# A change to a kernel

A Trainium2 kernel in raw Bass. Each change is traced through the code before it is run; then its result is given, and at the end why.

## The inputs

The reference program's inputs, by name, type and shape:

~~~text
x: float32 [16, 64, 128]
ctx_1024: float32 [16, 64, 128]
L0_xattn_igate_w: float32 [4, 384]
L0_xattn_igate_b: float32 [4]
L0_xattn_fgate_w: float32 [4, 384]
L0_xattn_fgate_b: float32 [4]
L0_xattn_out_w: float32 [128]
L0_ffn_input_ids: int32 [2, 64]
L0_ffn_gate_w: float32 [16, 128]
L0_ffn_gate_b: float32 [16]
L0_ffn_w13: float32 [16, 128, 128]
L0_ffn_w2: float32 [16, 128, 64]
L0_ffn_w13_s: float32 [128, 128]
L0_ffn_w2_s: float32 [128, 64]
L1_xattn_W_q: float32 [128, 128]
L1_xattn_b_q: float32 [128]
L1_xattn_W_k: float32 [128, 128]
L1_xattn_b_k: float32 [128]
L1_xattn_W_v: float32 [128, 128]
L1_xattn_b_v: float32 [128]
L1_xattn_W_o: float32 [128, 128]
L1_xattn_b_o: float32 [128]
L1_ffn_router_w: float32 [8, 128]
L1_ffn_w1: float32 [8, 512, 128]
L1_ffn_w2: float32 [8, 128, 512]
~~~

## The kernel

This version passes the check below. Parts that the changes do not touch are left out, as marked.

~~~python
import math
from contextlib import ExitStack
import concourse.bass as bass
from concourse import mybir
ALU = mybir.AluOpType
ACT = mybir.ActivationFunctionType
# ... lines 7 to 12 stand in the diff
S = 64
NB = 16
NT = NB * S // P
G = 2
TG = NT // G
N = TG * P
# ... lines 19 to 21 left out
H1, D1 = 16, 8
X0, TOP0 = 16, 4
PAIRS = X0 // 2 + 1
X1 = 8
FC = 4
XS = 256.0
HS = 16.0
# ... lines 29 to 31 left out
Q4 = NB * S // 4
LN_EPS = 1e-5
# ... lines 34 to 39 stand in the diff
                  ("out_w", 128), ("bv", 128), ("bo", 128), ("gate_b", 16), ("gate_w", 16), ("router_w", 8)):
    PACK[_name] = (_at, _at + _w)
    _at += _w
PACK_W = _at
def build_program(nc, x, ctx_t, ctx_v, pack, rows, w_first, w_second, qkvo, causal, ident_h, ident_b, sel_first, sel_second, out):
    with ExitStack() as stack:
        def sb(name, shape, dt=F32):
# ... lines 47 to 52 stand in the diff
        xr = sb("xr", [P, NT, E])
        ctxT = sb("ctxT", [P, NB * S])
        pk = sb("pk", [P, PACK_W])
        rw = sb("rw", [P, 2 * NQ + H0 * P])
        wq = sb("wq", [P, 4, E])
        cz = sb("cz", [P, S], BF16)
        idh = sb("idh", [P, P], F16)
# ... lines 60 to 64 left out
        ident = pc("ident")
# ... lines 66 to 68 left out
        def shared(name, width):
            arena = sb(name, [P, width])
            at = [0, 0, 0, 0]
            def take(life, shape, dt=F32):
                cols = 1
                for n in shape[1:]:
                    cols *= n
                cols = cols * (2 if dt == F16 else 4) // 4
                a = arena[0:shape[0], at[life]:at[life] + cols]
                at[life] += cols
                assert at[life] <= width, (name, at)
                if dt == F16:
                    a = a.bitcast(F16)
                if len(shape) > 2:
                    dims = " ".join(f"d{i}" for i in range(len(shape) - 1))
# ... lines 84 to 90 stand in the diff
        ve = sb("ve", [P, NT])
        rstd = sb("rstd", [P, NT])
        minus_half = sb("minus_half", [P, 16])
        xn = sb("xn", [P, NT, E])
# ... lines 95 to 124 left out
        khi = xhi = sb("xhi", [P, NB * S], F16)
        klo = xlo = sb("xlo", [P, NB * S], F16)
        kS = sb("kS", [P, 4, NB * S], F16)
        kM = sb("kM", [P, H1, NB * S], F16)
        wqr = sb("wqr", [P, 4, P])
# ... lines 130 to 137 stand in the diff
        plo = work(2, [P, 2, H1 * S], F16)
        pT = work(2, [P, 2, 2, H1 * S], F16)
        v1hi = sb("v1hi", [P, NB, 8, 18], F16)
        v1lo = sb("v1lo", [P, NB, 8, 18], F16)
        log_ps = sb("log_ps", [P, 1])
        idle = sb("idle", [P, N], F16)
        rs1 = sb("rs1", [P, H1])
        rs1b = sb("rs1b", [P, H1])
# ... lines 146 to 162 stand in the diff
        hlo = work(1, [P, 2, N], F16)
# ... lines 164 to 169 stand in the diff
            rdiff gates z_ready az_ready ez_ready ln_ready c_ready cmax_ready cm_ready en_ready
            cbc stT sttok_ready dpre dexp s0 cmat_ready cTp cT_ready o0 hsq_ready h_var h_ln h_rstd vmean_ready v0_ready v1_copied v1_biased bvs_ready
            fill_chain stat_chain row_chain head_chain route_chain
            logits lexp comb_zero comb_ready combTp combT_ready xhi_ready xlo_ready
# ... lines 174 to 180 stand in the diff
        def chain(eng, own):
            count = [0]
            def link(ins):
                count[0] += 1
                ins.then_inc(own, 1)
                eng.wait_ge(own, count[0])
            return link
# ... lines 188 to 196 stand in the diff
            return ps[:, 4 * g:4 * g + 2, 0:2 * 132].rearrange("p b (th c) -> p b th c", c=33)
# ... lines 198 to 201 left out
        def up_bank(n):
            return bank((3, 2, 0, 1)[n % 4])
        def sum_bank(q):
# ... lines 205 to 214 stand in the diff
            return slice(g * TG, (g + 1) * TG)
        @block.sync
        def _(sp):
            sp.dma_start(xr[:, gt(0), :], x_v[:, gt(0), :]).then_inc(in_x[0], 16)
            sp.dma_start(pk[:], pack).then_inc(s["in_pack"], 16)
            sp.dma_start(ctxT[:], ctx_t).then_inc(s["in_ctx"], 16)
            sp.dma_start(wq[:], qkvo).then_inc(s["in_qkvo"], 16)
            sp.dma_start(v0[:], ctx_v).then_inc(s["in_v"], 16)
            sp.dma_start(sel0[:], sel_first).then_inc(s["in_sel"], 16)
            for j in range(2):
                sp.dma_start(raw[:, j, 0:3 * P], w_first[j, :, :]).then_inc(raw_ready[j], 16)
            sp.wait_ge(s["khi_ready"], 1)
            sp.wait_ge(s["klo_ready"], 1)
# ... lines 228 to 231 left out
            with sp.Fori(1, PAIRS // 2) as i:
                for p in range(2):
                    sp.wait_ge(s["wsp_ready"], i * 4 + 2 * (p - 1))
# ... lines 235 to 250 stand in the diff
            def rsqrt(l, g):
                pool.wait_ge(s["var_ready"], l * G + g + 1)
                pool.tensor_tensor(rstd[:, gt(g)], ve[:, gt(g)], minus_half[:, 0:TG], ALU.pow).then_inc(s["rstd_ready"], 1)
            def key_mask(h):
                pool.tensor_scalar(kM[:, h, :], kS[:, h // 4, :], pc("headmask")[:, h % 4:h % 4 + 1], 1.0, ALU.mult, ALU.mult)\
                    .then_inc(s["kM_ready"], 1)
# ... lines 257 to 259 left out
            pool.memset(combt[:, :, :, X0:X0 + 1], XS).then_inc(s["comb_zero"], 1)
# ... lines 261 to 265 left out
            pool.wait_ge(s["xn_ready"], G)
            for h in range(H0):
                q = slice(h * D0, (h + 1) * D0)
                pool.tensor_scalar(ctxM[q, :, h, :], ctxT[q, :].rearrange("p (b s) -> p b s", s=S), D0 ** -0.5, 1.0,
                                   ALU.mult, ALU.mult).then_inc(s["ctxm_ready"], 1)
# ... lines 271 to 274 left out
            pool.tensor_tensor(v0g, v0g, vmean[:].unsqueeze(2).to_broadcast([P, NB * 4, D0]), ALU.subtract).then_inc(s["v0_ready"], 1)
            pool.wait_ge(s["kT_ready"], G)
            pool.tensor_scalar(khi[:], kT[:], 1.0, 1.0, ALU.mult, ALU.mult).then_inc(s["khi_ready"], 1)
            pool.wait_ge(s["khi_ready"], 1)
            pool.tensor_tensor(klo[:], kT[:], khi[:], ALU.subtract).then_inc(s["klo_ready"], 1)
            pool.wait_ge(s["klo_ready"], 1)
            def split_pair(j, p, arrivals):
                for q in range(2):
                    c = slice(0, 2 * P) if q == 0 else slice(2 * P, 3 * P)
                    n = 2 * j + q
                    pool.wait_ge(raw_ready[p], arrivals)
                    pool.wait_ge(s["wsp_ready"], n)
                    pool.tensor_scalar(raws[:, c], raw[:, p, c], XS, 1.0, ALU.mult, ALU.mult).then_inc(s["raws_ready"], 1)
                    pool.wait_ge((s["mm1"], s["mm2"])[q], reached(2 * j - 2))
                    pool.tensor_scalar(wsp[:, p, 0, c], raw[:, p, c], XS, 1.0, ALU.mult, ALU.mult).then_inc(s["wsp_hi"], 1)
                    pool.wait_ge(s["raws_ready"], n + 1)
# ... lines 291 to 296 stand in the diff
            split_pair(1, 1, 16)
            pool.wait_ge(s["v1hi_ready"], 1)
            pool.wait_ge(s["comb_ready"], G)
            pool.tensor_tensor(v1lo[:], v1[:], v1hi[:], ALU.subtract).then_inc(s["v1lo_ready"], 1)
            pool.wait_ge(s["in_qkvo"], 16)
            pool.wait_ge(s["kS_ready"], 16 * 16)
            for j in range(2, PAIRS):
# ... lines 304 to 306 left out
                if j == 7:
# ... lines 308 to 341 stand in the diff
            a.dma_start(rw[:], rows).then_inc(s["in_rows"], 16)
            a.dma_start(cz[:], causal).then_inc(s["in_cz"], 16)
            a.dma_start(idh[:], ident_h).then_inc(s["in_idh"], 16)
            a.dma_start(idb[:], ident_b).then_inc(s["in_idh"], 16)
            a.preload_act_table_set("natural_log_exp_and_others")
            def copy_xT(l, g, b):
                a.wait_ge(s["xnT_ready"], l * G + g + 1)
                a.activation(xT[:, tok(g)], bank(b), ACT.Copy).then_inc(s["xT_ready"], 1)
# ... lines 350 to 354 left out
            a.activation(lrow, lrow, ACT.Exp, scale=-1.0).then_inc(s["ez_ready"], 1)
            a.wait_ge(s["ez_ready"], 1)
            a.activation(lrow, lrow, ACT.Ln, bias=1.0).then_inc(s["ln_ready"], 1)
            for g in range(G):
                a.wait_ge(s["kproj"], g + 1)
                a.wait_ge(s["bqs_ready"], 1)
                a.activation(kT[:, tok(g)], bank(6 + g), ACT.Identity, bias=bks[:], scale=AS).then_inc(s["kT_ready"], 1)
            a.wait_ge(s["cm_ready"], 1)
            a.activation(enrow.rearrange("p (t f c) -> p t f c", t=TG, f=2),
                         nmrow.rearrange("p (t c) -> p t c", t=TG).unsqueeze(2).to_broadcast([P, TG, 2, S]), ACT.Exp, scale=-1.0).then_inc(s["en_ready"], 1)
# ... lines 365 to 367 left out
            for g in range(G):
                a.wait_ge(s["cTp"], g + 1)
                a.activation(cT[:, g, :], ps[:, 4 * g + 2:4 * g + 4, :], ACT.Copy).then_inc(s["cT_ready"], 1)
# ... lines 371 to 390 left out
            def split_x(l, k, g, b):
                copy_xT(l, g, b)
                a.wait_ge(s["kS_ready"], 16 * 16)
                a.activation(xhi[:, tok(g)], bank(b), ACT.Copy, scale=XS).then_inc(s["xhi_ready"], 1)
# ... lines 395 to 416 left out
            def silu_step(n, k):
                a.wait_ge(s["mm1"], n + 1)
                a.wait_ge(s["tmul"], reached(n - 1))
                a.activation(act[:, k, :], bank(k), ACT.Silu, scale=1 / (XS * XS)).then_inc(s["silu"], 1)
            def high_step(n, k):
                a.wait_ge(s["hmul"], n + 1)
                a.wait_ge(s["mm2"], reached(n - 1))
                a.activation(hhi[:, k, :], bank(4 + k), ACT.Copy).then_inc(s["hhi_r"], 1)
# ... lines 425 to 446 left out
            copy_xT(2, 1, 6)
            for jj in range(2):
                query_high(1, jj)
# ... lines 450 to 456 stand in the diff
                a.activation(phi[:, t % 2, :], prob[:, t % 2, :], ACT.Exp, bias=log_ps[:], scale=D1 ** -0.5 / (AS * AS))\
# ... lines 458 to 461 left out
            def gate_tanh(g):
                a.wait_ge(s["rdiff"], g + 1)
                a.activation(rt[:, g, 1, :, 0:X1], rt[:, g, 0, :, 0:X1], ACT.Tanh).then_inc(s["lexp"], 1)
            def copy_pT(t, part):
# ... lines 466 to 471 stand in the diff
                if i >= 4:
                    copy_oT(i - 4)
# ... lines 474 to 482 left out
            def gelu_step(n):
                a.wait_ge(s["mm1b"], n + 1)
                a.activation(up_bank(n), up_bank(n), ACT.Gelu, scale=1 / (XS * XS)).then_inc(s["gelu"], 1)
            def high1_step(n):
                a.wait_ge(s["gelu"], n + 1)
# ... lines 488 to 507 stand in the diff
            row = chain(v, s["row_chain"])
            head = chain(v, s["head_chain"])
            route = chain(v, s["route_chain"])
# ... lines 511 to 515 left out
            def ln_variance(l, g):
# ... lines 517 to 521 left out
                v.tensor_scalar(ve[:, gt(g)], mv[:, gt(g), 1], LN_EPS, None, ALU.add).then_inc(s["var_ready"], 1)
            def ln_apply(l, g):
                v.wait_ge(s["rstd_ready"], l * G + g + 1)
                if l:
                    v.wait_ge(s["xnT_ready"], l * G)
                for t in range(g * TG, (g + 1) * TG):
                    last = v.tensor_scalar(xn[:, t, :], xr[:, t, :], mv[:, t, 0:1], rstd[:, t:t + 1],
                                           ALU.subtract, ALU.mult)
                last.then_inc(s["xn_ready"], 1)
# ... lines 531 to 607 left out
            def low_x(l, k, g, b):
                v.wait_ge(s["xhi_ready"], k * G + g + 1)
                v.wait_ge(s["kS_ready"], 16 * 16)
                v.scalar_tensor_tensor(xlo[:, tok(g)], bank(b), XS, xhi[:, tok(g)], ALU.mult, ALU.subtract)\
                    .then_inc(s["xlo_ready"], 1)
# ... lines 613 to 700 left out
            def query_low(c, jj):
                v.wait_ge(s["qhi_ready"], 4 * c + 2 * jj + 2)
                for j in range(2 * jj, 2 * jj + 2):
                    q = qS[S:P, j, c * Q4:(c + 1) * Q4]
                    v.scalar_tensor_tensor(q, bank(qbank(c, jj))[S:P, (j % 2) * Q4:(j % 2 + 1) * Q4], bqs[S:P, j:j + 1], q,
                                           ALU.add, ALU.subtract).then_inc(s["qS_ready"], 1)
# ... lines 707 to 721 left out
            def divide(t):
# ... lines 723 to 727 left out
                last.then_inc(s["mul1"], 1)
            def negative_part(t):
                v.wait_ge(s["mul1"], t + 1)
                v.tensor_scalar(o1n[:], o1[:], 0.0, None, ALU.min).then_inc(s["min1"], 1)
            def numbers_only(t):
                v.wait_ge(s["min1"], t + 1)
                v.wait_ge(s["oTp"], reached(t - 1))
                v.scalar_tensor_tensor(o1c[:, t % 2, :], o1[:].rearrange("p h d -> p (h d)"), 0.0,
# ... lines 736 to 742 stand in the diff
                r = rt[:, g, :, :, 0:X1]
                lv = bank(logit_bank(1, g))[:, 0:TG * X0].rearrange("p (t x) -> p t x", x=X0)[:, :, 0:X1]
                route(v.tensor_copy(r[:, 2], lv))
                for t in range(TG):
                    last = v.max(top[:, g, t, :], r[:, 2, t, :])
                route(last)
                route(v.tensor_tensor(rsum[:, g, :].unsqueeze(2), top[:, g, :, 0:1], top[:, g, :, 1:2], ALU.add))
                v.scalar_tensor_tensor(r[:, 0], rsum[:, g, :].unsqueeze(2).to_broadcast([P, TG, X1]), -0.5, r[:, 2],
                                       ALU.mult, ALU.add).then_inc(s["rdiff"], 1)
            def route1_second(g):
                r = rt[:, g, :, :, 0:X1]
                route(v.memset(top[:, g, :, 2:], 3 * LOWEST))
                for t in range(TG):
                    last = v.match_replace(r[:, 3, t, :], top[:, g, t, :], r[:, 2, t, :], LOWEST)
# ... lines 757 to 766 stand in the diff
                    sums_of_weights(i - 3)
# ... lines 768 to 799 left out
            low_x(3, 1, 0, 2)
# ... lines 801 to 825 stand in the diff
                    invert_sums(t)
                    divide(t)
                if n in (1, 3):
# ... lines 829 to 850 stand in the diff
            def keep_warm(b, count):
                for _ in range(count):
                    mm(bank(b), idle[:, 0:P], idle[:], start=True, stop=True)
# ... lines 854 to 857 left out
            def transpose_norm(l, g, b):
                pe.wait_ge(s["xn_ready"], l * G + g + 1)
# ... lines 860 to 982 left out
            def down0(n, j, k, p, first, last):
# ... lines 984 to 986 left out
                for t in range(TG):
                    ts = slice(t * P, (t + 1) * P)
# ... lines 989 to 1033 left out
            def scores1(t):
# ... lines 1035 to 1041 left out
                last.then_inc(s["s1"], 1)
            def transpose_weights(t, part):
                pe.wait_ge(s["qS_ready"], 8)
                pe.wait_ge((s["phi_ready"], s["plo_ready"])[part], t + 1)
                pe.wait_ge(s["pT_ready"], reached(2 * t - 1 + part))
# ... lines 1047 to 1050 left out
            def weighted_values(t):
                pe.wait_ge(s["v1lo_ready"], 1)
                pe.wait_ge(s["pT_ready"], 2 * t + 2)
                if t == 5:
                    pe.wait_ge(s["ssub"], 7)
                elif t > 5:
                    pe.wait_ge(s["mul1"], 5 if t == 6 else 7)
                else:
                    pe.wait_ge(s["o1_ready"], reached(t))
                for c in range(8):
                    o = values_bank(t)[:, c * 36:(c + 1) * 36]
                    hi, lo = (pT[:, t % 2, part, c * P:(c + 1) * P] for part in range(2))
                    mm(o, hi, v1hi[:, 2 * t:2 * t + 2, c, :], start=True, stop=False)
                    mm(o, hi, v1lo[:, 2 * t:2 * t + 2, c, :], start=False, stop=False)
                    last = mm(o, lo, v1hi[:, 2 * t:2 * t + 2, c, :], start=False, stop=True)
# ... lines 1066 to 1101 stand in the diff
                if i == 0:
                    for jj in range(2):
# ... lines 1104 to 1116 left out
                if 4 <= i < NT - 1:
                    output_product(i - 4)
            transpose_weights(6, 0)
# ... lines 1120 to 1141 stand in the diff
                if n == 1:
# ... lines 1143 to 1162 stand in the diff
    import concourse.bacc as bacc
# ... lines 1164 to 1210 left out
    experts = [(w13[e], w2[e]) for e in range(X0)] + [(f["L0_ffn_w13_s"], f["L0_ffn_w2_s"])]
# ... lines 1212 to 1216 left out
    w_second = np.concatenate([f["L1_ffn_w1"].transpose(0, 2, 1),
# ... lines 1218 to 1240 left out
~~~

## The check

Each version is built for the chip and then run in the instruction-level simulator with its race detector on. The run must end, and the outputs must be finite and agree with the reference within bounds. A version can fail by a data race, a semaphore race, a deadlock, NaN or inf, wrong values, a read of memory that it has not written, or a refusal by the build. The simulator fills memory that was never written with NaN and refuses most reads of bytes that still belong to an earlier tile.

## Change 1, to the kernel above

~~~diff
--- before.py
+++ after.py
@@ -7,6 +7,7 @@
 F32 = mybir.dt.float32
 F16 = mybir.dt.float16
 BF16 = mybir.dt.bfloat16
+I32 = mybir.dt.int32
 AX_X = mybir.AxisListType.X
 P = 128
 E = 128
@@ -34,6 +35,11 @@
 NORM_EPS = 1e-8
 ROUTE_SCALE = 2.5
 LOWEST = -1e30
+SLOTS = 15
+ROW = 264
+DENSE = X1 * FC
+STEPS = DENSE + SLOTS
+FETCH = {DENSE - 2: 0, DENSE: 1, DENSE + 3: 2, DENSE + 7: 3}
 PACK = {}
 _at = 0
 for _name, _w in (("ident", 128), ("wg", 3 * 2 * 32), ("gb", 2), ("headmask", 4), ("bq", 4), ("bk", 1),
@@ -47,6 +53,8 @@
             return stack.enter_context(nc.sbuf_tensor(name, shape, dt))
         def sem(name):
             return stack.enter_context(nc.semaphore(name))
+        slots_x = nc.dram_tensor("slots_x", (SLOTS * P, ROW), F16, kind="Internal").ap()
+        slots_y = nc.dram_tensor("slots_y", (2 * N + SLOTS * P, E), F32, kind="Internal").ap()
         ps = stack.enter_context(nc.psum_tensor("ps", [P, 8, 512], F32))
         def bank(n):
             return ps[:, n, :]
@@ -84,7 +92,7 @@
                     a = a.rearrange(f"p ({dims}) -> p {dims}", **{f"d{i}": n for i, n in enumerate(shape[1:])})
                 return a
             return take
-        kept = shared("keys_or_scores", 10 * NB * S)
+        kept = shared("keys_or_scores", 8 * NB * S)
         work = shared("attention_or_experts", 8192)
         stats = sb("stats", [P, NT, 6])
         mv = sb("mv", [P, NT, 2])
@@ -130,8 +138,8 @@
         bks = sb("bks", [P, 1])
         v1 = sb("v1", [P, NB, 8, 18])
         bqs = sb("bqs", [P, 4])
+        weh = kept(1, [P, X1, 2 * N], F16)
         qS = kept(1, [P, 4, NB * S], F16)
-        we = kept(1, [P, X1, 2, 2 * N], F16)
         rmax = sb("rmax", [P, 2, H1])
         prob = work(2, [P, 2, H1 * S])
         phi = work(2, [P, 2, H1 * S], F16)
@@ -146,17 +154,26 @@
         o1 = sb("o1", [P, H1, D1])
         o1n = sb("o1n", [P, H1, D1])
         o1c = sb("o1c", [P, 2, E])
-        oT = sb("oT", [P, P])
+        oT = sb("oT", [P, 2, P])
         rt = sb("rt", [P, G, 6, TG, X0])
         top = sb("top", [P, G, TG, 8])
         rsum = sb("rsum", [P, G, TG])
         rrec = sb("rrec", [P, G, TG])
         combt = sb("combt", [P, G, TG, P], F16)
         combT = sb("combT", [P, G, N], F16)
-        gate1 = sb("gate1", [P, G, TG, X1])
+        gate1 = sb("gate1", [P, TG, X1])
+        gate2 = sb("gate2", [P, 2, TG])
+        tri = sb("tri", [P, 2, P], F16)
+        steps = sb("steps", [P, 4])
+        tile_no = sb("tile_no", [P, 16])
+        ones_x = sb("ones_x", [P, X1])
+        mask = sb("mask", [P, (TG + 1) * X1], F16)
+        place_i = sb("place_i", [P, TG, 2], I32)
+        owner_i = sb("owner_i", [P, 16], I32)
         raw = sb("raw", [P, 2, 2 * N])
         raws = kT
         wsp = sb("wsp", [P, 2, 2, 3 * P], F16)
+        wel = sb("wel", [P, X1, 2 * N], F16)
         act = work(1, [P, 2, N])
         gu = work(1, [P, 2, N])
         hhi = work(1, [P, 2, N], F16)
@@ -164,6 +181,14 @@
         work(3, [P, 6144])
         ehi = work(3, [P, 4, N], F16)
         elo = work(3, [P, 4, N], F16)
+        kept_m = kM[:].rearrange("p h c -> p (h c)")
+        _a, _b, _c = TG * 2 * ROW, SLOTS * 2 * P, SLOTS * 2 * E
+        xrow = kept_m[:, 0:_a].rearrange("p (t k c) -> p t k c", t=TG, k=2)
+        xsT = kept_m[:, _a:_a + _b].rearrange("p (n k c) -> p n k c", n=SLOTS, k=2)
+        yrow = kept_m[:, _a + _b:_a + _b + _c].bitcast(F32).rearrange("p (n c) -> p n c", n=SLOTS)
+        yback = kept_m[:, _a + _b + _c:_a + _b + _c + 16 * E].bitcast(F32).rearrange("p (k t c) -> p k t c", k=2, t=TG)
+        xslot = kS[:].rearrange("p j c -> p (j c)")[:, 0:SLOTS * ROW].rearrange("p (n c) -> p n c", n=SLOTS)
+        sorted_ = combt[:].rearrange("p g t c -> p (g t c)").bitcast(F32)[:, 0:256]
         names = """in_pack in_ctx in_rows in_v in_cz in_qkvo in_idh in_sel out_done
             ones_set idle_set var_ready rstd_ready xn_ready xnT_ready xT_ready
             wgc_ready ctxm_zero ctxm_ready kproj kT_ready khi_ready klo_ready kS_ready kM_ready kM_late wqr_ready vproj v1_zero v1hi_ready v1lo_ready bqs_ready
@@ -174,7 +199,9 @@
             raws_ready wsp_hi wsp_ready
             mm1 silu cbp tmul hmul hhi_r hlo_r mm2
             qproj qhi_ready qS_ready s1 smax ssub phi_ready sexp plo_ready pTp pT_ready av den1 rec1 mul1 min1 o1_ready oTp oT_ready oproj x_att bn3
-            raws1_ready wsp1_hi wsp1_ready mm1b gelu hhi1 hlo1 mm2b gate1_ready yacc""".split()
+            raws1_ready wsp1_hi wsp1_ready mm1b gelu hhi1 hlo1 mm2b gate1_ready yacc
+            consts_ready spare_ready in_fill homes_ready rows_hi rows_ready mask_ready rank_ready place_ready owner_ready sent
+            xsTp xsT_ready y_ready y_sent summed""".split()
         s = {n: sem(n) for n in names}
         def reached(count):
             return max(count, 0) if type(count) is int else count
@@ -188,9 +215,12 @@
         in_x = [sem(f"in_x{g}") for g in range(G)]
         raw_ready = [sem(f"raw_ready{p}") for p in range(2)]
         raw1_ready = [sem(f"raw1_ready{p}") for p in range(2)]
+        in_slots = [sem(f"in_slots{b}") for b in range(4)]
+        in_back = [sem(f"in_back{t}") for t in range(TG)]
         block = stack.enter_context(nc.Block())
         x_v = x.rearrange("(t p) e -> p t e", p=P)
         out_v = out.rearrange("(t p) e -> p t e", p=P)
+        back_v = slots_y[0:2 * N, :].rearrange("(k t p) c -> p k t c", k=2, p=P)
         def qbank(c, jj):
             return (4, 5, 2, 3)[2 * c + jj] if c < 2 else 7
         def head_outputs(g):
@@ -205,10 +235,16 @@
             return bank(4 + 2 * (q % 2))
         def values_bank(t):
             return bank(0 if t == 5 else 6)
-        def output_bank(t):
-            return bank(5 if t == 6 else 7)
-        def step(n):
-            return n // FC, n // FC // X1, n // FC % X1, n % FC
+        def turned(t):
+            b, c = (5, 0) if t == 7 else (7, P if t == 6 else 0)
+            return bank(b)[:, c:c + P]
+        def projected(t):
+            b, c = (5, P) if t == 7 else (7, 3 * P if t == 6 else 2 * P if t == 5 else P)
+            return bank(b)[:, c:c + P]
+        def batch(b):
+            return range(4 * b, min(4 * b + 4, SLOTS))
+        def rank_at():
+            return bank(7)[:, 256:256 + (TG + 1) * X1]
         def tok(g):
             return slice(g * N, (g + 1) * N)
         def gt(g):
@@ -235,16 +271,28 @@
                     sp.dma_start(raw[:, p, 0:3 * P], w_first[bass.ds(i * 2 + p, 1), :, :]).then_inc(raw_ready[p], 16)
             sp.wait_ge(s["wsp_ready"], 2 * (PAIRS - 2))
             sp.dma_start(raw[:, 0, 0:3 * P], w_first[PAIRS - 1, :, :]).then_inc(raw_ready[0], 16)
-            sp.wait_ge(s["wsp_ready"], 2 * PAIRS)
             for e in range(2):
-                sp.dma_start(raw[:, e, :], w_second[e, :, :]).then_inc(raw1_ready[e], 16)
+                sp.wait_ge(s["wsp_ready"], 2 * (PAIRS - 1 + e))
+                sp.dma_start(raw[:, 1 - e, :], w_second[e, :, :]).then_inc(raw1_ready[1 - e], 16)
+            sp.wait_ge(s["spare_ready"], 1)
+            sp.dma_start(slots_x.rearrange("(n p) c -> p n c", p=P), xslot).then_inc(s["in_fill"], 16)
             for e in range(2, X1):
                 sp.wait_ge(s["wsp1_ready"], 2 * e - 2)
-                sp.dma_start(raw[:, e % 2, :], w_second[e, :, :]).then_inc(raw1_ready[e % 2], 16)
-            for g in range(G):
-                sp.wait_ge(s["yacc"], X1 * (g + 1))
-                sp.dma_start(out_v[:, gt(g), :], xr[:, gt(g), :]).then_inc(s["out_done"], 16)
-            sp.wait_ge(s["out_done"], 16 * G)
+                sp.dma_start(raw[:, 1 - e % 2, :], w_second[e, :, :]).then_inc(raw1_ready[1 - e % 2], 16)
+            sp.wait_ge(s["sent"], 16 * 2 * TG)
+            for b in range(4):
+                n = batch(b)
+                sp.dma_start(xslot[:, n.start:n.stop, :],
+                             slots_x.rearrange("(n p) c -> p n c", p=P)[:, n.start:n.stop, :]).then_inc(in_slots[b], 16)
+            sp.wait_ge(s["yacc"], X1)
+            sp.dma_start(out_v[:, gt(0), :], xr[:, gt(0), :]).then_inc(s["out_done"], 16)
+            sp.wait_ge(s["y_sent"], 16 * SLOTS)
+            for t in (0, 2):
+                sp.dma_start(yback[:, :, t, :], back_v[:, :, t, :]).then_inc(in_back[t], 16)
+            for t in range(TG):
+                sp.wait_ge(s["summed"], t + 1)
+                sp.dma_start(out_v[:, TG + t, :], xr[:, TG + t, :]).then_inc(s["out_done"], 16)
+            sp.wait_ge(s["out_done"], 16 * (1 + TG))
         @block.gpsimd
         def _(pool):
             fill = chain(pool, s["fill_chain"])
@@ -291,6 +339,14 @@
                     pool.wait_ge(s["wsp_hi"], n + 1)
                     pool.tensor_tensor(wsp[:, p, 1, c], raws[:, c], wsp[:, p, 0, c], ALU.subtract).then_inc(s["wsp_ready"], 1)
             split_pair(0, 0, 16)
+            pool.iota(steps[:], [[P, 4]], base=0, channel_multiplier=0, allow_small_or_imprecise_dtypes=True)
+            pool.iota(tile_no[:], [[1, 16]], base=0, channel_multiplier=0, allow_small_or_imprecise_dtypes=True)
+            below = rt[:, 0].rearrange("p i t x -> p (i t x)")[:, 0:P]
+            fill(pool.iota(below, [[1, P]], base=0, channel_multiplier=-1, allow_small_or_imprecise_dtypes=True))
+            pool.memset(ones_x[:], 1.0)
+            pool.memset(mask[:], 0.0)
+            pool.memset(tri[:, 1, :], 1.0)
+            pool.tensor_scalar(tri[:, 0, :], below, 0.0, 1.0, ALU.is_ge, ALU.mult).then_inc(s["consts_ready"], 1)
             for g in range(G):
                 rsqrt(1, g)
             pool.wait_ge(s["xn_ready"], 2 * G)
@@ -308,34 +364,58 @@
                     pool.tensor_scalar(wqr[:].rearrange("p j (r f) -> p j r f", f=32),
                                        wq[:, 0, :].rearrange("p (j f) -> p j f", f=32).unsqueeze(2).to_broadcast([P, 4, 4, 32]),
                                        AS, 1.0, ALU.mult, ALU.mult).then_inc(s["wqr_ready"], 1)
-            for g in range(G):
-                rsqrt(2, g)
-            def split_expert(e, p, arrivals, parts=(0, 1)):
-                pool.wait_ge(raw1_ready[p], arrivals)
+            pool.wait_ge(s["kM_late"], H1 - 5)
+            pool.wait_ge(s["kM_ready"], 5)
+            pool.iota(xslot[:, :, 2 * P:ROW].bitcast(I32), [[P, SLOTS], [0, 4]], base=2 * N, channel_multiplier=1)\
+                .then_inc(s["spare_ready"], 1)
+            def split_expert(e, parts=(0, 1)):
+                p = 1 - e % 2
+                pool.wait_ge(raw1_ready[p], 16 * (e // 2 + 1))
                 for q in parts:
                     c = slice(q * N, (q + 1) * N)
                     n = 2 * e + q
                     pool.wait_ge(s["wsp1_ready"], n)
                     pool.tensor_scalar(raws[:, c], raw[:, p, c], XS, 1.0, ALU.mult, ALU.mult).then_inc(s["raws1_ready"], 1)
-                    pool.tensor_scalar(we[:, e, 0, c], raw[:, p, c], XS, 1.0, ALU.mult, ALU.mult).then_inc(s["wsp1_hi"], 1)
+                    pool.tensor_scalar(weh[:, e, c], raw[:, p, c], XS, 1.0, ALU.mult, ALU.mult).then_inc(s["wsp1_hi"], 1)
                     pool.wait_ge(s["raws1_ready"], n + 1)
                     pool.wait_ge(s["wsp1_hi"], n + 1)
-                    pool.tensor_tensor(we[:, e, 1, c], raws[:, c], we[:, e, 0, c], ALU.subtract).then_inc(s["wsp1_ready"], 1)
+                    pool.tensor_tensor(wel[:, e, c], raws[:, c], weh[:, e, c], ALU.subtract).then_inc(s["wsp1_ready"], 1)
+            split_expert(0)
+            split_expert(1, (0,))
+            for g in range(G):
+                rsqrt(2, g)
             pool.wait_ge(s["mm2"], 2 * PAIRS)
             pool.wait_ge(s["xn_ready"], 3 * G)
-            split_expert(0, 0, 16)
-            split_expert(1, 1, 16)
+            split_expert(1, (1,))
+            split_expert(2)
             for t in range(NT):
                 pool.wait_ge(s["sexp"], t + 1)
                 pool.wait_ge(s["pTp"], reached(2 * t - 2))
                 pool.tensor_tensor(plo[:, t % 2, :], prob[:, t % 2, :], phi[:, t % 2, :], ALU.subtract).then_inc(s["plo_ready"], 1)
-                if 1 <= t < 5:
-                    split_expert(2 + (t - 1) // 2, (t - 1) // 2, 16 * 2, parts=((t - 1) % 2,))
                 if t == NT - 2:
                     rsqrt(3, 0)
+            pool.iota(xrow[:, :, :, 2 * P:ROW].bitcast(I32), [[P, TG], [N, 2], [0, 4]], base=0, channel_multiplier=1)\
+                .then_inc(s["homes_ready"], 1)
+            pool.wait_ge(s["gate1_ready"], 1)
+            for e in range(3, 5):
+                split_expert(e)
             rsqrt(3, 1)
-            for e in range(4, X1):
-                split_expert(e, e % 2, 16 * (e // 2 + 1))
+            for e in range(5, X1):
+                split_expert(e)
+            pool.wait_ge(s["in_fill"], 16)
+            pool.wait_ge(s["homes_ready"], 1)
+            pool.wait_ge(s["rows_hi"], 1)
+            pool.wait_ge(s["rows_ready"], 1)
+            pool.wait_ge(s["place_ready"], 1)
+            for t in range(TG):
+                for k in range(2):
+                    pool.indirect_dma_start(slots_x, bass.IndirectOffsetOnAxis(place_i[:, t, k:k + 1], 0),
+                                            xrow[:, t, k, :], None).then_inc(s["sent"], 16)
+            for n in range(SLOTS):
+                pool.wait_ge(in_slots[n // 4], 16)
+                pool.wait_ge(s["y_ready"], n + 1)
+                pool.indirect_dma_start(slots_y, bass.IndirectOffsetOnAxis(xslot[:, n, 2 * P:2 * P + 2].bitcast(I32), 0),
+                                        yrow[:, n, :], None).then_inc(s["y_sent"], 16)
         @block.scalar
         def _(a):
             a.dma_start(xr[:, gt(1), :], x_v[:, gt(1), :]).then_inc(in_x[1], 16)
@@ -450,7 +530,7 @@
             def copy_oT(t):
                 a.wait_ge(s["oTp"], t + 1)
                 a.wait_ge(s["oproj"], reached(t))
-                a.activation(oT[:], output_bank(t)[:, 0:P], ACT.Copy).then_inc(s["oT_ready"], 1)
+                a.activation(oT[:, 0, :], turned(t), ACT.Copy).then_inc(s["oT_ready"], 1)
             def exp_scores(t):
                 a.wait_ge(s["ssub"], t + 1)
                 a.wait_ge(s["pTp"], reached(2 * t - 2))
@@ -466,6 +546,10 @@
                 a.wait_ge(s["pTp"], 2 * t + part + 1)
                 a.wait_ge(s["av"], reached(t - 1))
                 a.activation(pT[:, t % 2, part, :].bitcast(F32), bank(4 + part), ACT.Copy).then_inc(s["pT_ready"], 1)
+            def copy_two_oT():
+                a.wait_ge(s["oTp"], 7)
+                a.wait_ge(s["oproj"], 5)
+                a.activation(oT[:].rearrange("p i c -> p (i c)"), bank(7)[:, 0:2 * P], ACT.Copy).then_inc(s["oT_ready"], 2)
             for i in range(NT):
                 if i < 4:
                     query_high(2 + i // 2, i % 2)
@@ -488,20 +572,30 @@
                 a.wait_ge(s["mm2b"], reached(n - 3))
                 a.activation(ehi[:, n % 4, :], up_bank(n), ACT.Copy, scale=HS).then_inc(s["hhi1"], 1)
             gelu_step(0)
-            copy_pT(7, 0)
-            for n in range(G * X1 * FC):
-                if n + 1 < G * X1 * FC:
+            for n in range(STEPS):
+                if n + 1 < STEPS:
                     gelu_step(n + 1)
                 high1_step(n)
-                if n == 0:
+                if n < 2:
+                    copy_pT(7, n)
+                if n == 1:
                     gate_tanh(0)
-                    copy_pT(7, 1)
-                if n in (2, 4, 7):
-                    copy_oT({2: 5, 4: 6, 7: 7}[n])
-                if n == 15:
-                    split_x(3, 1, 1, 5)
-                if n == 19:
+                if n == 3:
+                    copy_two_oT()
+                if n == 5:
+                    copy_oT(7)
+                if n == 10:
+                    a.wait_ge(s["xn_ready"], 4 * G)
+                    a.wait_ge(s["s1"], NT)
+                    a.activation(xrow[:, :, :, 0:P], xn[:, gt(1), :].unsqueeze(2).to_broadcast([P, TG, 2, P]), ACT.Copy, scale=XS)\
+                        .then_inc(s["rows_hi"], 1)
+                if n == 12:
+                    copy_xT(3, 1, 5)
+                if n == 16:
                     gate_tanh(1)
+            a.wait_ge(s["y_sent"], 16 * SLOTS)
+            for t in (1, 3):
+                a.dma_start(yback[:, :, t, :], back_v[:, :, t, :]).then_inc(in_back[t], 16)
         @block.vector
         def _(v):
             stat = chain(v, s["stat_chain"])
@@ -736,7 +830,7 @@
                                        o1n[:].rearrange("p h d -> p (h d)"), ALU.max, ALU.add).then_inc(s["o1_ready"], 1)
             def add_attention(t):
                 v.wait_ge(s["oproj"], t + 1)
-                v.tensor_tensor(xr[:, t, :], xr[:, t, :], output_bank(t)[:, P:2 * P], ALU.add).then_inc(s["x_att"], 1)
+                v.tensor_tensor(xr[:, t, :], xr[:, t, :], projected(t), ALU.add).then_inc(s["x_att"], 1)
             def route1_first(g):
                 v.wait_ge(s["logits"], G + g + 1)
                 v.wait_ge(s["combTp"], G)
@@ -757,10 +851,58 @@
                 route(last)
                 route(v.tensor_scalar(r[:, 4], r[:, 3], LOWEST / 2, 0.5 / (XS * HS), ALU.is_lt, ALU.mult))
                 v.wait_ge(s["lexp"], G + g + 1)
-                v.scalar_tensor_tensor(gate1[:, g], r[:, 1], 1.0, r[:, 4], ALU.add, ALU.mult).then_inc(s["gate1_ready"], 1)
+                v.scalar_tensor_tensor(gate1[:], r[:, 1], 1.0, r[:, 4], ALU.add, ALU.mult).then_inc(s["gate1_ready"], 1)
             def x_stats(t):
                 v.wait_ge(s["x_att"], t + 1)
                 v.bn_stats(stats[:, t, :], xr[:, t, :]).then_inc(s["bn3"], 1)
+            def add_two():
+                v.wait_ge(s["oproj"], 7)
+                v.tensor_tensor(xr[:, 5:7, :], xr[:, 5:7, :], bank(7)[:, 2 * P:4 * P].rearrange("p (t e) -> p t e", e=E), ALU.add)\
+                    .then_inc(s["x_att"], 2)
+            def choose():
+                r = rt[:, 1, :, :, 0:X1]
+                route(v.memset(top[:, 1, :, 2:], 3 * LOWEST))
+                for t in range(TG):
+                    last = v.match_replace(r[:, 3, t, :], top[:, 1, t, :], r[:, 2, t, :], LOWEST)
+                route(last)
+                v.wait_ge(s["consts_ready"], 1)
+                v.tensor_scalar(mask[:, 0:TG * X1].rearrange("p (t x) -> p t x", x=X1), r[:, 3], LOWEST / 2, None, ALU.is_lt)\
+                    .then_inc(s["mask_ready"], 1)
+            mine = sorted_[:, 96:128].rearrange("p (t x) -> p t x", x=X1)
+            def place():
+                full = sorted_[:, 0:32].rearrange("p (x m) -> p x m", m=4)
+                tiles, ends, base = sorted_[:, 32:40], sorted_[:, 40:48], sorted_[:, 48:56]
+                slot = sorted_[:, 64:96].rearrange("p (t x) -> p t x", x=X1)
+                past = sorted_[:, 128:256].rearrange("p (n x) -> p n x", x=X1)
+                v.wait_ge(s["rank_ready"], 1)
+                rank, total = rank_at()[:, 0:TG * X1].rearrange("p (t x) -> p t x", x=X1), rank_at()[:, TG * X1:]
+                route(v.tensor_tensor(full, total.unsqueeze(2).to_broadcast([P, X1, 4]), steps[:].unsqueeze(1).to_broadcast([P, X1, 4]),
+                                      ALU.is_gt))
+                route(v.tensor_reduce(tiles, full, AX_X, ALU.add))
+                route(v.tensor_tensor_scan(ends, ones_x[:], tiles, 0.0, ALU.mult, ALU.add))
+                route(v.tensor_tensor(base, ends, tiles, ALU.subtract))
+                route(v.scalar_tensor_tensor(slot, base.unsqueeze(1).to_broadcast([P, TG, X1]), float(P), rank, ALU.mult, ALU.add))
+                v.wait_ge(s["mask_ready"], 1)
+                route(v.tensor_tensor(mine, slot, mask[:, 0:TG * X1].rearrange("p (t x) -> p t x", x=X1), ALU.mult))
+                for t in range(TG):
+                    last = v.max(top[:, 1, t, :], mine[:, t, :])
+                route(last)
+                v.tensor_scalar(place_i[:], top[:, 1, :, 0:2], -1.0, None, ALU.add).then_inc(s["place_ready"], 1)
+                route(v.tensor_tensor(past, ends.unsqueeze(1).to_broadcast([P, 16, X1]), tile_no[:].unsqueeze(2).to_broadcast([P, 16, X1]),
+                                      ALU.is_le))
+                own = rt[:, 1, 5, 0, :]
+                route(v.tensor_reduce(own, past, AX_X, ALU.add))
+                v.tensor_scalar(owner_i[:], own, X1 - 1.0, None, ALU.min).then_inc(s["owner_ready"], 1)
+            def place_gates():
+                r = rt[:, 1, :, :, 0:X1]
+                route(v.tensor_scalar(r[:, 4], r[:, 3], LOWEST / 2, 0.5 / (XS * HS), ALU.is_lt, ALU.mult))
+                v.wait_ge(s["lexp"], 2 * G)
+                route(v.scalar_tensor_tensor(r[:, 1], r[:, 1], 1.0, r[:, 4], ALU.add, ALU.mult))
+                route(v.tensor_tensor(r[:, 0], mine, top[:, 1, :, 0:1].to_broadcast([P, TG, X1]), ALU.is_equal))
+                route(v.tensor_tensor(r[:, 0], r[:, 0], r[:, 1], ALU.mult))
+                route(v.tensor_reduce(gate2[:, 0, :], r[:, 0], AX_X, ALU.add))
+                route(v.tensor_reduce(gate2[:, 1, :], r[:, 1], AX_X, ALU.add))
+                route(v.tensor_tensor(gate2[:, 1, :], gate2[:, 1, :], gate2[:, 0, :], ALU.subtract))
             for i in range(NT):
                 largest(i)
                 if i >= 3:
@@ -801,25 +943,33 @@
             route1_first(0)
             add_attention(4)
             x_stats(4)
-            route1_second(0)
             def low1_step(n):
                 v.wait_ge(s["hhi1"], n + 1)
                 v.wait_ge(s["mm2b"], reached(n - 3))
                 v.scalar_tensor_tensor(elo[:, n % 4, :], up_bank(n), HS, ehi[:, n % 4, :], ALU.mult, ALU.subtract)\
                     .then_inc(s["hlo1"], 1)
-            def add_expert(q):
-                g, e = q // X1, q % X1
-                v.wait_ge(s["mm2b"], FC * q + FC)
-                v.wait_ge(s["gate1_ready"], g + 1)
-                v.wait_ge(s["yacc"], q)
-                for t in range(TG):
-                    x_t = xr[:, g * TG + t, :]
-                    last = v.scalar_tensor_tensor(x_t, sum_bank(q)[:, t * P:(t + 1) * P], gate1[:, g, t, e:e + 1], x_t, ALU.mult, ALU.add)
+            def add_expert(e):
+                v.wait_ge(s["mm2b"], FC * e + FC)
+                v.wait_ge(s["gate1_ready"], 1)
+                v.wait_ge(s["yacc"], e)
+                for t in range(TG):
+                    last = v.scalar_tensor_tensor(xr[:, t, :], sum_bank(e)[:, t * P:(t + 1) * P], gate1[:, t, e:e + 1], xr[:, t, :],
+                                                  ALU.mult, ALU.add)
                 last.then_inc(s["yacc"], 1)
-            for n in range(G * X1 * FC):
+            def copy_slots(b):
+                n = batch(b)
+                v.wait_ge(s["xsTp"], b + 1)
+                v.tensor_copy(xsT[:, n.start:n.stop, :, :].rearrange("p n k c -> p (n k c)"), bank(5)[:, 0:len(n) * P].bitcast(F16))\
+                    .then_inc(s["xsT_ready"], 1)
+            def result_row(i):
+                v.wait_ge(s["mm2b"], DENSE + i + 1)
+                v.tensor_copy(yrow[:, i, :], sum_bank(i)[:, 0:P]).then_inc(s["y_ready"], 1)
+            for n in range(STEPS):
                 low1_step(n)
-                if n % FC == 0 and n:
+                if n % FC == 0 and 0 < n <= DENSE:
                     add_expert(n // FC - 1)
+                if n > DENSE:
+                    result_row(n - DENSE - 1)
                 if n in (0, 2):
                     t = 6 + n // 2
                     sums_of_weights(t)
@@ -829,22 +979,41 @@
                     t = 6 + n // 2
                     negative_part(t)
                     numbers_only(t)
-                if n in (4, 6, 9):
-                    t = {4: 5, 6: 6, 9: 7}[n]
-                    add_attention(t)
-                    x_stats(t)
-                if n == 9:
+                if n == 3:
+                    route1_second(0)
+                if n == 5:
+                    add_two()
+                    x_stats(5)
+                    x_stats(6)
+                if n == 7:
+                    add_attention(7)
+                    x_stats(7)
                     v.wait_ge(s["bn3"], NT)
                     ln_variance(3, 1)
+                if n == 9:
+                    ln_apply(3, 1)
                 if n == 11:
-                    ln_apply(3, 1)
+                    v.wait_ge(s["rows_hi"], 1)
+                    v.scalar_tensor_tensor(xrow[:, :, :, P:2 * P], xn[:, gt(1), :].unsqueeze(2).to_broadcast([P, TG, 2, P]), XS,
+                                           xrow[:, :, :, 0:P], ALU.mult, ALU.subtract).then_inc(s["rows_ready"], 1)
+                if n == 14:
+                    route1_first(1)
+                    choose()
                 if n == 17:
-                    low_x(3, 1, 1, 5)
-                if n == 18:
-                    route1_first(1)
-                if n == 21:
-                    route1_second(1)
-            add_expert(G * X1 - 1)
+                    place()
+                if n == 19:
+                    place_gates()
+                if n in FETCH:
+                    copy_slots(FETCH[n])
+            result_row(SLOTS - 1)
+            for t in range(TG):
+                v.wait_ge(in_back[t], 16)
+                for k in range(2):
+                    x_t = xr[:, TG + t, :]
+                    last = v.scalar_tensor_tensor(x_t, yback[:, k, t, :], gate2[:, k, t:t + 1], x_t, ALU.mult, ALU.add)
+                    if k == 0:
+                        route(last)
+                last.then_inc(s["summed"], 1)
         @block.tensor
         def _(pe):
             mm = pe.matmul
@@ -1066,36 +1235,87 @@
                 last.then_inc(s["av"], 1)
             def transpose_values(t):
                 pe.wait_ge(s["o1_ready"], t + 1)
-                if t == 6:
+                if t == 7:
                     pe.wait_ge(s["pT_ready"], 2 * NT)
                 else:
-                    pe.wait_ge(s["x_att"], 6 if t == 7 else t)
+                    pe.wait_ge(s["x_att"], min(t, 5))
                 pe.wait_ge(s["qS_ready"], 16)
-                pe.transpose(output_bank(t)[:, 0:P], o1c[:, t % 2, :], ident).then_inc(s["oTp"], 1)
+                pe.transpose(turned(t), o1c[:, t % 2, :], ident).then_inc(s["oTp"], 1)
             def output_product(t):
-                pe.wait_ge(s["oT_ready"], t + 1)
-                mm(output_bank(t)[:, P:2 * P], oT[:], wq[:, 3, :], start=True, stop=True).then_inc(s["oproj"], 1)
+                pe.wait_ge(s["oT_ready"], 7 if t == 5 else t + 1)
+                mm(projected(t), oT[:, 1 if t == 6 else 0, :], wq[:, 3, :], start=True, stop=True).then_inc(s["oproj"], 1)
             def up1(n):
-                q, g, e, c = step(n)
+                pe.wait_ge(s["hlo1"], reached(n - 3))
+                e, c = n // FC, n % FC
                 pe.wait_ge(s["wsp1_ready"], 2 * e + 1)
-                pe.wait_ge(s["hlo1"], reached(n - 3))
                 cs = slice(c * P, (c + 1) * P)
-                mm(up_bank(n), we[:, e, 0, cs], xhi[:, tok(g)], start=True, stop=False)
-                mm(up_bank(n), we[:, e, 0, cs], xlo[:, tok(g)], start=False, stop=False)
-                mm(up_bank(n), we[:, e, 1, cs], xhi[:, tok(g)], start=False, stop=True).then_inc(s["mm1b"], 1)
+                mm(up_bank(n), weh[:, e, cs], xhi[:, tok(0)], start=True, stop=False)
+                mm(up_bank(n), weh[:, e, cs], xlo[:, tok(0)], start=False, stop=False)
+                mm(up_bank(n), wel[:, e, cs], xhi[:, tok(0)], start=False, stop=True).then_inc(s["mm1b"], 1)
             def down1(n):
-                q, g, e, c = step(n)
+                e, c = n // FC, n % FC
                 cs = slice(N + c * P, N + (c + 1) * P)
                 pe.wait_ge(s["wsp1_ready"], 2 * e + 2)
                 pe.wait_ge(s["hlo1"], n + 1)
                 if c == 0:
-                    pe.wait_ge(s["yacc"], reached(q - 1))
+                    pe.wait_ge(s["yacc"], reached(e - 1))
                 for t in range(TG):
                     ts = slice(t * P, (t + 1) * P)
-                    o = sum_bank(q)[:, ts]
-                    mm(o, ehi[:, n % 4, ts], we[:, e, 0, cs], start=(c == 0 and t == 0), stop=False, skip_group_check=True)
-                    mm(o, ehi[:, n % 4, ts], we[:, e, 1, cs], start=False, stop=False, skip_group_check=True)
-                    last = mm(o, elo[:, n % 4, ts], we[:, e, 0, cs], start=False, stop=(c == FC - 1), skip_group_check=True)
+                    o = sum_bank(e)[:, ts]
+                    mm(o, ehi[:, n % 4, ts], weh[:, e, cs], start=(c == 0 and t == 0), stop=False, skip_group_check=True)
+                    mm(o, ehi[:, n % 4, ts], wel[:, e, cs], start=False, stop=False, skip_group_check=True)
+                    last = mm(o, elo[:, n % 4, ts], weh[:, e, cs], start=False, stop=(c == FC - 1), skip_group_check=True)
+                last.then_inc(s["mm2b"], 1)
+            def ranks():
+                pe.wait_ge(s["consts_ready"], 1)
+                pe.wait_ge(s["mask_ready"], 1)
+                o = rank_at()
+                mm(o, tri[:, 0, :], mask[:], start=True, stop=False, skip_group_check=True)
+                for t in range(1, TG):
+                    mm(o[:, t * X1:TG * X1], tri[:, 1, :], mask[:, 0:(TG - t) * X1], start=False, stop=False, skip_group_check=True)
+                for t in range(TG):
+                    last = mm(o[:, TG * X1:], tri[:, 1, :], mask[:, t * X1:(t + 1) * X1], start=False, stop=(t == TG - 1),
+                              skip_group_check=True)
+                last.then_inc(s["rank_ready"], 1)
+            def owners():
+                pe.wait_ge(s["owner_ready"], 1)
+                _, found = nc.values_load_multi_w_load_instructions(
+                    owner_i[0:1, 0:SLOTS], engines=(mybir.EngineType.PE,), min_val=0, max_val=X1 - 1,
+                    skip_runtime_bounds_check_because="VectorE clamps the count of experts that end before a slot to the last expert")
+                return found
+            def transpose_slots(b):
+                pe.wait_ge(in_slots[b], 16)
+                pe.wait_ge(s["xsT_ready"], b)
+                for i, n in enumerate(batch(b)):
+                    for k in range(2):
+                        c = (2 * i + k) * S
+                        last = pe.transpose(bank(5)[:, c:c + S].bitcast(F16), xslot[:, n, k * P:(k + 1) * P], idh[:])
+                last.then_inc(s["xsTp"], 1)
+            def of_expert(w, e, c):
+                return w[:, bass.ds(e, 1), c * P:(c + 1) * P].rearrange("p a m -> p (a m)")
+            def slot_up(i, e):
+                n = DENSE + i
+                pe.wait_ge(s["xsT_ready"], i // 4 + 1)
+                pe.wait_ge(s["hlo1"], n - 3)
+                for c in range(FC):
+                    o = up_bank(n)[:, c * P:(c + 1) * P]
+                    high, low = of_expert(weh, e, c), of_expert(wel, e, c)
+                    mm(o, high, xsT[:, i, 0, :], start=True, stop=False)
+                    mm(o, high, xsT[:, i, 1, :], start=False, stop=False)
+                    last = mm(o, low, xsT[:, i, 0, :], start=False, stop=True)
+                last.then_inc(s["mm1b"], 1)
+            def slot_down(i, e):
+                n = DENSE + i
+                pe.wait_ge(s["hlo1"], n + 1)
+                pe.wait_ge(s["yacc"], min(X1, 7 + i))
+                pe.wait_ge(s["y_ready"], reached(i - 1))
+                o = sum_bank(i)[:, 0:P]
+                for c in range(FC):
+                    cs = slice(c * P, (c + 1) * P)
+                    high, low = of_expert(weh, e, FC + c), of_expert(wel, e, FC + c)
+                    mm(o, ehi[:, n % 4, cs], high, start=(c == 0), stop=False, skip_group_check=True)
+                    mm(o, ehi[:, n % 4, cs], low, start=False, stop=False, skip_group_check=True)
+                    last = mm(o, elo[:, n % 4, cs], high, start=False, stop=(c == FC - 1), skip_group_check=True)
                 last.then_inc(s["mm2b"], 1)
             for i in range(NT):
                 scores1(i)
@@ -1120,22 +1340,23 @@
             weighted_values(5)
             transpose_weights(6, 1)
             pe.wait_ge(s["ssub"], NT)
-            keep_warm(3, 5)
+            keep_warm(3, 8)
             transpose_norm(3, 0, 2)
             transpose_values(4)
-            keep_warm(3, 2)
+            keep_warm(3, 3)
             router(3, 1, 0, X1, "router_w")
+            keep_warm(3, 3)
             pe.wait_ge(s["xlo_ready"], G + 1)
             pe.wait_ge(s["xhi_ready"], G + 1)
             up1(0)
+            up1(1)
+            pe.wait_ge(s["mul1"], 6)
+            up1(2)
             output_product(4)
             transpose_weights(7, 0)
             weighted_values(6)
-            up1(1)
             transpose_weights(7, 1)
-            pe.wait_ge(s["mul1"], 6)
-            up1(2)
-            for n in range(G * X1 * FC):
+            for n in range(STEPS):
                 if n == 0:
                     transpose_values(5)
                     pe.wait_ge(s["rdiff"], 1)
@@ -1143,20 +1364,37 @@
                     weighted_values(7)
                 if n == 2:
                     transpose_values(6)
-                if n in (3, 5, 8):
-                    output_product({3: 5, 5: 6, 8: 7}[n])
-                if n == 5:
+                if n == 4:
+                    output_product(5)
+                    output_product(6)
                     transpose_values(7)
-                if n == 13:
+                if n == 6:
+                    output_product(7)
+                if n == 11:
                     pe.wait_ge(s["x_att"], NT)
                     transpose_norm(3, 1, 5)
-                if n == 16:
+                if n == 13:
                     router(3, 1, 1, X1, "router_w")
-                if n == X1 * FC - 3:
-                    pe.wait_ge(s["xlo_ready"], 2 * G)
-                if n + 3 < G * X1 * FC:
-                    up1(n + 3)
-                down1(n)
+                if n == 15:
+                    ranks()
+                if n == 24:
+                    owner = owners()
+                if n in FETCH:
+                    transpose_slots(FETCH[n])
+                if n < DENSE:
+                    if n + 3 < DENSE:
+                        up1(n + 3)
+                    if n == DENSE - 1:
+                        slot_up(0, owner[0])
+                        slot_up(1, owner[1])
+                    down1(n)
+                    if n == DENSE - 1:
+                        slot_up(2, owner[2])
+                else:
+                    i = n - DENSE
+                    if i + 3 < SLOTS:
+                        slot_up(i + 3, owner[i + 3])
+                    slot_down(i, owner[i])
 def kernel(**inputs):
     import numpy as np
     import ml_dtypes
~~~

### Trace

1. The diff, in order.
- Constants: SLOTS=15, ROW=264, DENSE=32, STEPS=47, FETCH at 30, 32, 35, 39.
- DRAM `slots_x`, `slots_y`; `kept` cut from 10240 to 8192 columns; `weh` in `kept(1)` before `qS`; `wel` separate.
- `oT` doubled; `gate1`, `gate2`, `tri`, `mask`, `place_i`, `owner_i` and similar; views over `kM`, `kS`, `combt`.
- New semaphores; `turned`/`projected` in banks 7 and 5; `rank_at` in bank 7.
- SP: reordered expert loads, slot fill, fetch, return. Pool: iotas, earlier `split_expert`, scatters.
- ACT: the `copy_pT(7, ·)` calls move, plus `copy_two_oT` and row copies. DVE: `choose`, `place`, `place_gates`, slot results.
- PE: `ranks`, `owners`, slot matmuls, a reordered prologue and step schedule.

2. Sizes. N=512 and X1=8. `weh` is 8·1024 F16 = 4096 columns and `qS` is 2048, so `kept(1)` takes 6144 of 8192. Over `kM` (16384 elements): 2112 + 3840 + 3840 + 2048 = 11840. `xslot` takes 3960 of 4096, and `sorted_` 256 of 512 fp32. These fit. The total SBUF sum and life 0 of `kept` are in lines left out.

3. Does 15 slots suffice? There are 1024 assignments over 8 experts. The sum of ceil(c/128) is at most floor((1024 + 8·127)/128) = 15. `tri[:,0]` is 1 where j−p ≥ 0, giving an inclusive rank from 1. The loop over t adds earlier tiles, and `place_i` subtracts 1. Home ids are `P*t + N*k + p`, matching `back_v`. Spare ids start at 2N, run to 2N+1919 and stay in `slots_y`. Arithmetic holds.

4. Who writes `xslot` before the fill DMA? The iota writes the ids, the earlier `kS` copies write the rest, and SP waits `spare_ready`. Pool waits `in_fill` before scattering, and SP waits `sent` ≥ 128, the full total of 8 scatters. `y_sent` ≥ 240 is the full total of 15. Totals, not partial counts, so the sharing does no harm.

5. Raw buffers on SP. Expert 0 goes to `raw[1]` after `wsp_ready` ≥ 16 (pair 7 split). Expert 1 goes to `raw[0]` after 18. Expert e waits for 2e−2, which is expert e−2 complete. Those loads are ordered. `raws` is less clear: `split_expert(0)` writes `raws[:, 0:512]` with `wait_ge(wsp1_ready, 0)`, while the low part of n=17 read `raws[:, 256:384]` on the same Pool queue and 18 is not awaited there. Each core owns the same partitions in both instructions, so the Trainium skill's cross-core warning (GPSIMD Engine Reference) does not hit this write after read. Lines 304 to 306 are left out; this remains a doubt only.

6. PE prologue. `up1(1)` takes bank 2, last used by `transpose_norm(3, 0, 2)`. `xhi_ready` and `xlo_ready` ≥ 3 come first. `up1(2)` takes bank 0 after `mul1` ≥ 6, the division of `weighted_values(5)`. `up1(0)` uses bank 3, the warm-up bank. These close.

7. Who still reads bank 4 when the experts' sums start there? `sum_bank(0)` = `bank(4 + 2*(0 % 2))` = bank 4. `copy_pT(t, part)` reads `bank(4 + part)`, so `copy_pT(7, 0)` also reads bank 4, filled by `transpose_weights(7, 0)`.
Before the change, ACT ran `gelu_step(0)`, `copy_pT(7, 0)`, then the loop with `high1_step(0)`. The copy therefore preceded `hhi1`=1.
After it, ACT runs `gelu_step(0)`, `gelu_step(1)`, `high1_step(0)`, and then `if n < 2: copy_pT(7, n)`. `hhi1` reaches 1 before the copy is issued.

8. PE from there. After `transpose_weights(7, 0)` come `weighted_values(6)` (`pT_ready` ≥ 2·6+2 = 14) and `transpose_weights(7, 1)` (`reached(2*7 - 1 + 1)` = 14). `copy_pT(7, 0)` makes `pT_ready` 15, so neither covers it. At n=0: `transpose_values(5)` waits `o1_ready` ≥ 6, `x_att` ≥ 5, `qS_ready` ≥ 16; then `rdiff` ≥ 1; `up1(3)` waits `hlo1` ≥ 0 and `wsp1_ready` ≥ 1. Then `down1(0)` waits `wsp1_ready` ≥ 2, `hlo1` ≥ 1, `yacc` ≥ 0. It issues `mm(o, ehi..., start=(c == 0 and t == 0))` into bank 4.

9. Does any of these waits carry the copy indirectly? `hlo1`=1 comes from `low1_step(0)` on DVE after `hhi1` ≥ 1, which no longer follows the copy. `x_att` ≥ 5 is `add_attention(4)`, fed by `output_product(4)` and `copy_oT(4)`, both before the loop. `rdiff` and `o1_ready` 6 are also older. The first wait for 15 or 16 on `pT_ready` is `weighted_values(7)` at n=1, after `down1(0)`. So nothing orders ACT's read of bank 4 before PE's write. After `high1_step(0)`, ACT starts its 512-column copy just as DVE does the 512-column `low1_step(0)`, and PE follows directly. The Trainium skill's "PSUM — Partial Sum Buffer" says that a TensorE write and a ScalarE read of one bank and quadrant at once raise a collision, with wrong read data.

10. Part 1: `copy_pT(7, 1)` reads bank 5. Its next writer is `transpose_values(7)` at n=4, behind `wait_ge(pT_ready, 16)`. That one closes; only part 0 lost its cover.

11. Remaining places. `copy_two_oT` needs `oTp` ≥ 7 and `oproj` ≥ 5; PE supplies `transpose_values(6)` at n=2 and consumes at n=4, so no cycle. `ln_apply(3, 1)` at DVE n=9 needs Pool's `rsqrt(3, 1)`, which follows `gate1_ready` from DVE n=3 and experts 3 and 4, so no cycle. ACT's `rows_hi` waits `xn_ready` ≥ 8 and `s1` ≥ 8 before overwriting `kM`. Ranks use bank 7 after `mask_ready`.

12. Weighing. The `raws` reuse is a doubt. The bank 4 pair, `copy_pT(7, 0)` on ACT against `down1(0)` on PE, has no ordering edge in the printed waits and is met before any slot routing starts. The forecast is a data race on PSUM bank 4.

Verdict before the run: it fails with a data race (chance of passing: 7 in 100).

### Result

The version was refused by the build.

~~~text
AssertionError: scalar_tensor_tensor: in0 lowers to [[1024, 128], [128, 4], [0, 2], [1, 128]], which has 3 free dimensions of more than one element; the compiler back end takes at most two besides the partition dimension (contiguous dimensions merge: slice or rearrange the operand so that they do, or issue one scalar_tensor_tensor per outer index) (the compiler back end: "ScalarTensorTensor instruction requires 2D or 3D inputs")
  line 1476, in kernel: build_program(nc, out=out, **args)
  line 599, in build_program: @block.vector
  line 997, in _: v.scalar_tensor_tensor(xrow[:, :, :, P:2 * P], xn[:, gt(1), :].unsqueeze(2).to_broadcast([P, TG, 2, P]), XS,
~~~

## Trying a fix

VectorE's `rows_ready` call fails the build. `xn[:, gt(1), :].unsqueeze(2).to_broadcast([P, TG, 2, P])` gives in0 tile step 128 count 4, step 0 count 2, and step 1 count 128. The zero step cannot merge, so three free dimensions remain where two are allowed. The change added this call. `xrow` merges, because its tile step 528 is twice its copy step 264. One call per copy removes the broadcast, keeps both copies, and increments `rows_ready` on the second call. The other printed `scalar_tensor_tensor` operands have at most two.

Tracing stopped there, so the bank 4 race of steps 7 to 9 remained untested. PE needs `pT_ready` at 15 before `down1(0)`; a wait there keeps the new ACT order.

~~~diff
--- before.py
+++ after.py
@@ -995,6 +995,8 @@
                 if n == 11:
                     v.wait_ge(s["rows_hi"], 1)
-                    v.scalar_tensor_tensor(xrow[:, :, :, P:2 * P], xn[:, gt(1), :].unsqueeze(2).to_broadcast([P, TG, 2, P]), XS,
-                                           xrow[:, :, :, 0:P], ALU.mult, ALU.subtract).then_inc(s["rows_ready"], 1)
+                    for k in range(2):
+                        last = v.scalar_tensor_tensor(xrow[:, :, k, P:2 * P], xn[:, gt(1), :], XS,
+                                                      xrow[:, :, k, 0:P], ALU.mult, ALU.subtract)
+                    last.then_inc(s["rows_ready"], 1)
                 if n == 14:
                     route1_first(1)
@@ -1360,4 +1362,5 @@
                 if n == 0:
                     transpose_values(5)
+                    pe.wait_ge(s["pT_ready"], 2 * NT - 1)
                     pe.wait_ge(s["rdiff"], 1)
                 if n == 1:
~~~

Each call now has at most two free dimensions, and `rows_ready` still rises once. The wait for 15 closes no cycle: `copy_pT(7, 0)` needs `mm1b` at 2, `pTp` at 15 and `av` at 6, all issued by PE earlier. Later faults may still show, since the TensorE block was never built: register loads in `owners`, dynamic weight slices, the `raws` reuse, or life 0 of `kept` under the early `weh` writes. These leave the odds near even. Chance of passing: 56 in 100.

The patched version failed with a data race.

~~~text
RaceCondition: Single-core race (core 0)
WRITE(kT) without proper synchronization with prior op READ(kT) which is Pool instruction #89, but this WRITE is only synchronized with Pool instructions through #88.
Prior Instruction I-343 :  PL TensorTensor wait:S[wsp_hi]>=18 out=[dt.float16@wsp_set+640:[[1536, 128], [1, 128]]] in=[dt.float32@kT_set+256:[[1024, 128], [1, 128]], dt.float16@wsp_set+256:[[1536, 128], [1, 128]]] op=AluOpType.subtract  update:S[wsp_ready]++1
Current Instruction I-349 :  PL TensorScalarPtr wait:S[wsp1_ready]>=0 out=[dt.float32@kT_set:[[1024, 128], [1, 512]]] in=[dt.float32@raw_set+1024:[[2048, 128], [1, 512]], 256, 1] op0=AluOpType.mult reverse0=False op1=AluOpType.mult reverse1=False apply_transpose=False is_tensor_scalar_addr=False is_scalar_tensor_tensor=False is_tensor_tensor_scan=False negate_second_output=False  update:S[raws1_ready]++1
~~~

### A second try, on top of the first

The run shows that the first try removed the build refusal, and that a fault hidden behind it, step 5's doubt, is real. The message's prior I-343 is the low part of pair 8 (n=17): it reads `raws[:, 256:384]`, since `raws = kT`, and raises `wsp_ready` to 18. Current I-349 is `split_expert(0)`, writing `raws[:, 0:512]` after only `wsp1_ready` >= 0. Earlier, SP waited `wsp_ready` >= 18 before loading expert 0, so `raw1_ready` carried that read. The change lowered the wait to 16 for `raw[1]` and moved `split_expert(0)` ahead of Pool's wait for `mm2`, leaving Pool covered only through #88. Program order on Pool does not satisfy the check. Pool needs `wsp_ready` >= `2 * PAIRS` before expert 0. Waiting there keeps the early load; raising SP's wait would undo it. Later `raws` writes wait on `wsp1_ready` >= n.

~~~diff
--- before.py
+++ after.py
@@ -381,4 +381,5 @@
                     pool.wait_ge(s["wsp1_hi"], n + 1)
                     pool.tensor_tensor(wel[:, e, c], raws[:, c], weh[:, e, c], ALU.subtract).then_inc(s["wsp1_ready"], 1)
+            pool.wait_ge(s["wsp_ready"], 2 * PAIRS)
             split_expert(0)
             split_expert(1, (0,))
~~~

The 18th increment comes from the reported read itself, so the write to `raws` is now ordered after it. Pool issued all nine pairs earlier, so the wait adds no cycle. The whole kernel now builds, including the TensorE block. The run reached only the start of the expert splits, so the early `weh` writes, the reused `kM` and `kS` bytes, the dynamic slices and the scatters remain unproved. These keep the odds moderate. Chance of passing: 60 in 100.

The patched version passed the check.

The passing run confirms legal row writes and an order for `raws`. It does not show that the bank 4 wait was needed: no run omitted it once the kernel built. The patched version was not run on a chip. The patch cures the reported faults and keeps both row copies and the early load of expert 0. Pool gives up starting that split before pair 8's low part completes. The wait on `wsp_ready` answers the detector's rule. By the Trainium skill's GPSIMD Engine Reference, a core starts its share of the next instruction only after its share of the one before, and both instructions cover all 128 partitions. The run therefore does not show that a chip would have needed this wait.

## Why change 1 failed

The deciding rule, at most two free dimensions for `scalar_tensor_tensor` after contiguous ones merge, comes from the build's message. Before the change this row write did not exist.

The second rule is the detector's: a Pool instruction's write must be ordered, by a wait or an explicit drain, after an earlier Pool instruction's read of the same bytes, though both are on one queue. Before the change, SP's wait for `2 * PAIRS` ahead of the load of expert 0 protected `raws`.

On a chip. The build refuses this version, so no program exists and nothing reaches a chip.

The trace in hindsight. No step visited the DVE block `if n == 11:`. Step 1 listed ACT's "row copies" but not this instruction, and steps 2 to 11 never lowered a new operand to steps and counts, so its legality was assumed. Knowledge of the builder's limit was also needed.

Step 5 found the missing order on `raws`, with the right instructions and counts, but kept it as a doubt because each core owns the same partitions in both. The check asks for the wait all the same, and the second run stopped there.

Steps 7 to 9 traced a missing order between `copy_pT(7, 0)` and `down1(0)` on bank 4. Their counts agree with the code: the earlier PE waits reach only 14 on `pT_ready`, and the copy makes 15. That race was never reported, because the build stopped first and the first try already added the wait. The patched version does not have it.

Step 12 ranked this race as the likely failure, although a build refusal precedes every simulated event and the `raws` reuse was left as a doubt.

To carry over. When a change adds a `scalar_tensor_tensor`, above all one with a broadcast in a middle dimension, write each operand as steps and counts, merge contiguous dimensions, and check that at most two free ones remain before tracing any ordering. When a change lowers a wait ahead of a load, look for every buffer whose reuse that wait also protected, even between instructions of one queue.
